# A change to a kernel

A Trainium2 kernel in raw Bass. Each change is traced through the code before it is run; then its result is given, and at the end why.

## The kernel

This version passes the check below. Parts that the changes do not touch are left out, as marked.

~~~python
from contextlib import ExitStack
import numpy as np
import concourse.bass as bass
from concourse import mybir
ALU = mybir.AluOpType
ACT = mybir.ActivationFunctionType
AX = mybir.AxisListType
F32 = mybir.dt.float32
F16 = mybir.dt.float16
BF16 = mybir.dt.bfloat16
I32 = mybir.dt.int32
P = 128
GATES = 3
R, Z, C = range(GATES)
STEPS = 16
LOW = 1024.0
PLOW = 2048.0
FP16_MAX = 65504.0
LEAD = 9
FILL = 40
def moe_gru_kernel(nc, x, cond, gate_w, gate_b, time_w, time_b, ew1, eb1, ew2, eb2, sw1, sb1, sw2, sb2,
                   w_z, u_z, c_z, b_z, w_r, u_r, c_r, b_r, w_h, u_h, c_h, b_h, branch_mask, out):
    B, T, D = x.shape
    E, _, H = ew1.shape
    BR = E + 1
    KC = D // P
    TC = P
    CH = T // TC
    COLS = TC * B
    HALF = COLS // 2
    BODIES = TC // STEPS
    HT = H // P
    SC = STEPS * B
    ST = KC * B
    THIRD = T // 3
    assert HT == BODIES and KC == 2 and B == 2 and D == 2 * P
    w_in = [w_r, w_z, w_h]
    u_in = [u_r, u_z, u_h]
    c_in = [c_r, c_z, c_h]
    b_in = [b_r, b_z, b_h]
    products = [(g, m, k) for g in range(GATES) for m in range(KC) for k in range(KC)]
    windows = [(2, 1), (3, 0), (3, 1), (4, 0), (4, 1), (6, 0), (6, 1), (7, 0), (7, 1), (9, 0), (9, 1), (10, 0)]
    TAIL_PRODUCTS = {w: (p,) for w, p in zip(windows, products)}
    pieces = [(g, m, b) for g in range(GATES) for m in range(KC) for b in range(B)]
    TAIL_PIECES = {t: [] for t in (4, 5, 8, 9, 10, 11, 12, 13)}
    for t, p in zip((4, 4, 5, 5, 8, 8, 9, 10, 11, 11, 12, 13), pieces):
        TAIL_PIECES[t].append(p)
    ROW_B1, ROW_BG, ROW_COND = 0, BR * HT, BR * HT + GATES * KC
    ROWS = ROW_COND + B * KC
    ctx = ExitStack()
    with ctx:
        def sb(name, shape, dt=F32):
            return ctx.enter_context(nc.sbuf_tensor(name, shape, dt))
        def pb(name):
            return ctx.enter_context(nc.psum_tensor(name, [P, 512], F32))
        def sem(name):
            return ctx.enter_context(nc.semaphore(name))
        x_rows = sb("x_rows", [P, CH, B, D])
        feat = sb("feat", [P, KC, T * B])
        gate_scale = sb("gate_scale", [P, 2, T * B])
        expert_w = sb("expert_w", [P, BR, B])
# ... lines 62 to 64 left out
        up_w = sb("up_w", [P, BR, KC, P])
        down_w = sb("down_w", [P, BR, D])
        hidden = sb("hidden", [P, 2, COLS])
        bias1_now = sb("bias1_now", [P, BR])
# ... lines 69 to 105 left out
        before = sb("before", [B, E, E])
# ... lines 107 to 110 left out
        P_HI, P_LO, A_HI, A_LO, Q_HI, Q_LO, H_HI, H_LO = range(8)
        tanh_out = sb("tanh_out", [P, GATES, ST])
        st = sb("st", [P, 9, ST])
        PP, V, VV, A, AA, ZZ, QQ, HK, HH = range(9)
        gate_ps = [pb("r_ps"), pb("z_ps"), pb("c_ps")]
        up_ps = [pb("up0_ps"), pb("up1_ps")]
        y_ps = pb("y_ps")
# ... lines 118 to 142 left out
        scales_made = sem("scales_made")
        up_in = [sem(f"up_in{e}") for e in range(BR)]
        down_in = [sem(f"down_in{e}") for e in range(BR)]
        up_done = sem("up_done")
        down_done = sem("down_done")
        gelu_done = sem("gelu_done")
        scaled = sem("scaled")
        bias1_ready = sem("bias1_ready")
# ... lines 151 to 158 left out
        state = sem("state")
        body_h = sem("body_h")
        body_added = sem("body_added")
        h_unscaled = sem("h_unscaled")
        turned = sem("turned")
        turned_copied = sem("turned_copied")
        out_written = sem("out_written")
        PARTS_STEP, STATE_STEP = 8, 9
        block = ctx.enter_context(nc.Block())
        @block.sync
        def _(sp):
            for i in range(CH):
                sp.dma_start(x_rows[:, i, :, :],
                             x[:, i * P:(i + 1) * P, :].rearrange("b p d -> p b d")).then_inc(x_in[i], 16)
            sp.sem_inc(up_done, BR)
            sp.sem_inc(down_done, BR)
            sp.sem_inc(out_written, 2 * 16)
            def load_tile(c, j):
                units = c * (BODIES * BR) + j * BR
                for e in range(BR):
                    w1 = ew1[e, :, :] if e < E else sw1
                    w2 = ew2[e, :, :] if e < E else sw2
                    sp.wait_ge(up_done, units + (e + 1))
                    sp.dma_start(up_w[:, e, :, :],
                                 w1.rearrange("(k p) n -> p k n", p=P)[:, :, bass.ds(j * P, P)]
                                 ).then_inc(up_in[e], 16)
                    sp.wait_ge(down_done, units + (e + 1))
                    sp.dma_start(down_w[:, e, :], w2[bass.ds(j * P, P), :]).then_inc(down_in[e], 16)
            def store_body(n):
                sp.wait_ge(turned_copied, n + 2)
                for b in range(B):
                    sp.dma_start(out[b, bass.ds(n * STEPS, STEPS), :], out_rows[b:SC:B, :]
                                 ).then_inc(out_written, 16)
            lag = LEAD + 2
            with sp.Fori(0, lag // BODIES) as c:
                with sp.Fori(0, BODIES) as j:
                    load_tile(c, j)
            with sp.Fori(0, lag % BODIES) as j:
                load_tile(lag // BODIES, j)
            with sp.Fori(lag % BODIES, BODIES) as j:
                load_tile(lag // BODIES, j)
                store_body(j + (lag // BODIES * BODIES - lag))
            with sp.Fori(lag // BODIES + 1, CH) as c:
                with sp.Fori(0, BODIES) as j:
                    load_tile(c, j)
                    store_body(c * BODIES + j - lag)
            with sp.Fori(CH * BODIES - lag, CH * BODIES) as n:
                store_body(n)
            sp.wait_ge(out_written, (CH * BODIES + 1) * 2 * 16)
        @block.gpsimd
        def _(pool):
            pool.memset(ones[:, :], 1.0).then_inc(ident_made, 1)
            pool.memset(ident[:, :], 0.0).then_inc(pool_chain, 1)
            pool.wait_ge(pool_chain, 1)
            pool.affine_select(out=ident[:, :], in_=ident[:, :], compare_op=ALU.not_equal, fill=1.0,
                               base=0, pattern=[[-1, P]], channel_multiplier=1).then_inc(ident_made, 1)
            pool.wait_ge(ident_made, 2)
            pool.tensor_copy(ident16[:, :], ident[:, :]).then_inc(ident_made, 1)
            pool.wait_ge(umax_local, 1)
            pool.partition_all_reduce(uall[:, :], umax[:, :], P,
                                      bass.bass_isa.ReduceOp.max).then_inc(umax_shared, 1)
            pool.sem_inc(split_ready, 1)
            pool.memset(out_feat[:, :, :], 0.0).then_inc(body_added, 1)
            CHAIN0, PER_SPLIT = 1, 3
            def wait_apart(semaphore, value):
                pool.wait_ge(semaphore, value)
                pool.sem_inc(pool_passed, 1)
            def split(c, j):
                n = c * BODIES + j
                chain = n * PER_SPLIT + CHAIN0
                src = xpart[:, :, bass.ds(j * SC, SC)]
                if isinstance(j, int) and j == 0:
                    pool.wait_ge(xp_ready, (c + 1) * (GATES * KC * B) + 1)
                wait_apart(injected, n + 1)
                pool.tensor_copy(xsplit[:, 0, :, :], src).then_inc(pool_chain, 1)
                wait_apart(pool_chain, chain + 1)
                pool.tensor_tensor(xrest[:, :, :], src, xsplit[:, 0, :, :],
                                   ALU.subtract).then_inc(pool_chain, 1)
                wait_apart(pool_chain, chain + 2)
                pool.tensor_copy(xsplit[:, 1, :, :], xrest[:, :, :]).then_inc(pool_chain, 1)
                pool.wait_ge(pool_chain, chain + 3)
                pool.tensor_tensor(xsplit[:, 2, :, :], xrest[:, :, :], xsplit[:, 1, :, :],
                                   ALU.subtract).then_inc(split_ready, 1)
            def add_body(c, j):
                n = c * BODIES + j
                wait_apart(body_h, n + 1)
                pool.tensor_scalar(h_true[:, :, :], h_body[:, :, :], w_scale[:, :], None, ALU.mult
                                   ).then_inc(h_unscaled, 1)
                wait_apart(h_unscaled, n + 1)
                wait_apart(turned, n + 1)
                pool.tensor_tensor(out_feat[:, :, :], h_true[:, :, :],
                                   feat[:, :, bass.ds(c * COLS + j * SC, SC)], ALU.add
                                   ).then_inc(body_added, 1)
            split(0, 0)
            with pool.Fori(0, CH - 1) as c:
                with pool.Fori(0, BODIES - 1) as j:
                    split(c, j + 1)
                    add_body(c, j)
                split(c + 1, 0)
                add_body(c, BODIES - 1)
            with pool.Fori(0, BODIES - 1) as j:
                split(CH - 1, j + 1)
                add_body(CH - 1, j)
            add_body(CH - 1, BODIES - 1)
        @block.scalar
        def _(act):
            b1_rows = eb1.rearrange("e (t p) -> e t p", p=P)
            small_count = 0
            for e in range(BR):
                src = b1_rows[e, :, :] if e < E else sb1.rearrange("(t p) -> t p", p=P)
                act.dma_start(small_rows[ROW_B1 + e * HT:ROW_B1 + (e + 1) * HT, :], src).then_inc(small_in, 16)
            for g in range(GATES):
# ... lines 271 to 284 left out
            act.dma_start(mask_rows[:, :], branch_mask).then_inc(mats_in, 16)
            act.sem_inc(gelu_done, 1)
            act.sem_inc(xp_ready, 1)
            act.wait_ge(cols_copied, 1)
            act.activation(cond_tanh[:, :], small_cols[:, ROW_COND:ROW_COND + B * KC], ACT.Tanh,
                           scale=0.5).then_inc(silu_tanh, 1)
            act.wait_ge(logits_shifted, 1)
            act.activation(score[:, :], logit[:, :], ACT.Exp).then_inc(exp_made, 1)
            def gelu_half(c, j, e, half):
                units = (c * BODIES + j) * BR
                if half == 0:
                    if e == 0:
                        act.wait_ge(bias1_ready, c * BODIES + j + 1)
                    act.wait_ge(up_done, units + (BR + e + 1))
                    if e != 1:
                        act.wait_ge(down_done, units + (BR if e == 0 else BR + e - 1))
                cols = slice(half * HALF, (half + 1) * HALF)
                act.activation(hidden[:, e % 2, cols], up_ps[e % 2][:, cols], ACT.Gelu_apprx_tanh,
                               bias=bias1_now[:, e:e + 1]).then_inc(gelu_done, 1)
            def gate_tanh(t, g):
                act.wait_ge(preact, t * GATES + g + 1)
                act.activation(tanh_out[:, g, :].rearrange("p (m b) -> p m b", b=B),
                               gate_v[g][:, :, t, :], ACT.Tanh,
                               scale=1.0 if g == C else 0.5).then_inc(act_done, 1)
            def input_part(c, g, m, b):
                if m == 0 and b == 0:
                    act.wait_ge(xp_done, c * GATES + (g + 1))
                    if g == 0:
                        act.wait_ge(split_ready, c * BODIES + 1)
                act.activation(
                    xpart[:, g * KC + m, :].rearrange("p (t b) -> p t b", b=B)[:, :, b],
                    xp_ps[g % 2][:, m * COLS:(m + 1) * COLS].rearrange("p (t b) -> p t b", b=B)[:, :, b],
                    ACT.Identity, bias=gate_bias[:, g, m, b:b + 1]).then_inc(xp_ready, 1)
            def copy_rows(n):
                act.wait_ge(out_written, n * (2 * 16))
                act.wait_ge(turned, n + 1)
                act.activation(out_rows[:, :], rows_ps[0:SC, 0:D], ACT.Copy).then_inc(turned_copied, 1)
            def gru_body(c, j, ffn=None, tail=None):
                for t in range(STEPS):
                    for g in range(GATES):
                        gate_tanh(t, g)
                    e, phase = divmod(t, 3)
                    if ffn and e < BR and phase < 2:
                        gelu_half(*ffn, e, phase)
                    if t == 2:
                        copy_rows(c * BODIES + j)
                    if tail is not None:
                        for piece in TAIL_PIECES.get(t, ()):
                            input_part(tail, *piece)
                act.drain()
                act.sem_inc(preact, -STEPS * GATES)
            def feed_forward(c, j):
                for e in range(BR):
                    for half in range(2):
                        gelu_half(c, j, e, half)
            with act.Fori(0, BODIES) as j:
                feed_forward(0, j)
            for pieces in TAIL_PIECES.values():
                for piece in pieces:
                    input_part(0, *piece)
            feed_forward(1, 0)
            with act.Fori(0, CH - 2) as c:
                with act.Fori(0, BODIES - 1) as j:
                    gru_body(c, j, ffn=(c + 1, j + 1))
                gru_body(c, BODIES - 1, ffn=(c + 2, 0), tail=c + 1)
            with act.Fori(0, BODIES - 1) as j:
                gru_body(CH - 2, j, ffn=(CH - 1, j + 1))
            gru_body(CH - 2, BODIES - 1, tail=CH - 1)
            with act.Fori(0, BODIES) as j:
                gru_body(CH - 1, j)
            copy_rows(CH * BODIES)
        @block.vector
        def _(dve):
            chain = [0]
            def link(ins):
                chain[0] += 1
                ins.then_inc(setup_chain, 1)
                dve.wait_ge(setup_chain, chain[0])
            dve.memset(before[:, :, :], 0.0)
            dve.memset(parts[:, :, :, :], 0.0).then_inc(part_ready, PARTS_STEP)
            dve.memset(h_body[:, :, :], 0.0)
            link(dve.memset(picked[:, :], 1.0))
            dve.memset(st[:, :, :], 0.0).then_inc(state, STATE_STEP)
            for e in range(1, E):
                dve.memset(before[:, e, 0:e], 1.0)
            link(dve.memset(gate_scale[:, :, :], 0.0))
            dve.wait_ge(rows_turned, 1)
            dve.tensor_copy(small_cols[:, :], y_ps[:, 0:ROWS]).then_inc(cols_copied, 1)
            for i in range(CH):
                dve.wait_ge(x_turned, i + 1)
                dve.tensor_copy(feat[:, :, i * COLS:(i + 1) * COLS].rearrange("p k (t b) -> p k b t", b=B),
                                xp_ps[i % 2][:, :].rearrange("p (k b t) -> p k b t", k=KC, b=B)
                                ).then_inc(x_copied, 1)
            dve.wait_ge(x_copied, CH)
            dve.wait_ge(mats_in, 16 * 16)
            link(dve.tensor_reduce(umax[:, :], uf[:, :, :, :].rearrange("p g k n -> p (g k n)"), AX.X,
                                   ALU.max, apply_absolute_value=True))
            dve.tensor_scalar(umax[:, :], umax[:, :], 2.0 ** -100, None, ALU.max).then_inc(umax_local, 1)
            dve.wait_ge(umax_shared, 1)
            link(dve.tensor_scalar(w_scale[:, :].bitcast(I32), uall[:, :].bitcast(I32), 0x7F800000, None,
# ... lines 385 to 403 left out
            link(dve.scalar_tensor_tensor(cond_silu[:, :], cond_tanh[:, :], 1.0,
                                          small_cols[:, ROW_COND:ROW_COND + B * KC], ALU.add, ALU.mult))
            dve.tensor_scalar(cond_silu[:, :], cond_silu[:, :], 0.5, None, ALU.mult).then_inc(silu_made, 1)
            for s, (lo, hi) in enumerate(((0, THIRD), (THIRD, 2 * THIRD), (2 * THIRD, T))):
                last = dve.tensor_reduce(
# ... lines 409 to 451 left out
            dve.tensor_tensor(branch_rows[:, :].rearrange("e (t b) -> e t b", b=B),
                              mask_rows[:, :].unsqueeze(2).broadcast_to([BR, T, B]),
                              y_ps[0:BR, 16:16 + B].unsqueeze(1).broadcast_to([BR, T, B]), ALU.mult
                              ).then_inc(scales_made, 1)
            dve.wait_ge(scales_made, 1)
            def bias1(c, j):
                dve.wait_ge(gelu_done, (c * BODIES + j) * (2 * BR) + 1)
                src = small_cols[:, 0:BR * HT].rearrange("p (e t) -> p e t", e=BR)
                dve.tensor_scalar(bias1_now[:, :].unsqueeze(2), src[:, :, bass.ds(j, 1)], 1.0, None,
                                  ALU.mult).then_inc(bias1_ready, 1)
            def scale_half(c, j, e, half):
                dve.wait_ge(gelu_done, (c * BODIES + j) * (2 * BR) + (2 * e + half + 2))
                cols = hidden[:, e % 2, half * HALF:(half + 1) * HALF]
                if e in (1, 2):
                    w = gate_scale[:, e - 1, bass.ds(c * COLS + half * HALF, HALF)]
                    dve.tensor_tensor(cols, cols, w, ALU.mult).then_inc(scaled, 1)
                else:
                    v = cols.rearrange("p (t b) -> p t b", b=B)
                    w = expert_w[:, e, :].unsqueeze(1).broadcast_to([P, HALF // B, B])
                    dve.tensor_tensor(v, v, w, ALU.mult).then_inc(scaled, 1)
            def residual(c, quarter):
                if quarter == 0:
                    dve.wait_ge(down_done, (c + 1) * (BODIES * BR) + BR)
                k, half = divmod(quarter, 2)
                here = feat[:, k, bass.ds(c * COLS + half * HALF, HALF)]
                at = k * COLS + half * HALF
                dve.tensor_tensor(here, y_ps[:, at:at + HALF], here, ALU.add).then_inc(feat_ready, 1)
            def gru_body(c, j, ffn=None, tail=None):
                n = c * BODIES + j
                for t in range(STEPS):
# ... lines 482 to 491 left out
                    dve.wait_ge(state, s0)
                    dve.scalar_tensor_tensor(p(P_HI), tr, 1.0, s(HH), ALU.add, ALU.mult).then_inc(part_ready, 1)
                    dve.scalar_tensor_tensor(s(PP), tr, 1.0, s(HK), ALU.add, ALU.mult).then_inc(state, 1)
                    dve.wait_ge(state, s0 + 1)
                    dve.scalar_tensor_tensor(p(P_LO), p(P_HI), -PLOW, s(PP), ALU.mult, ALU.add
                                             ).then_inc(part_ready, 1)
                    if ffn and t == 0:
                        bias1(*ffn)
                    dve.wait_ge(act_done, gate0 + 2)
                    dve.scalar_tensor_tensor(s(VV), tz, 1.0, s(HK), ALU.add, ALU.mult).then_inc(state, 1)
                    dve.scalar_tensor_tensor(s(V), tz, 1.0, s(HH), ALU.add, ALU.mult).then_inc(state, 1)
                    dve.tensor_scalar(s(ZZ), tz, 1.0, half_s[:, :], ALU.add, ALU.mult).then_inc(state, 1)
                    dve.wait_ge(state, s0 + 3)
                    dve.tensor_tensor(p(A_HI), prev, s(V), ALU.subtract).then_inc(part_ready, 1)
                    dve.scalar_tensor_tensor(s(AA), s(VV), -LOW / PLOW, s(HK), ALU.mult, ALU.add
                                             ).then_inc(state, 1)
                    dve.tensor_tensor(s(A), prev, s(V), ALU.subtract).then_inc(state, 1)
# ... lines 509 to 512 left out
                    dve.tensor_tensor(p(Q_HI), s(ZZ), tc, ALU.mult).then_inc(part_ready, 1)
                    dve.scalar_tensor_tensor(s(QQ), tc, LOW, s(ZZ), ALU.mult, ALU.mult).then_inc(state, 1)
                    dve.wait_ge(state, s0 + 7)
                    dve.scalar_tensor_tensor(p(Q_LO), p(Q_HI), -LOW, s(QQ), ALU.mult, ALU.add
                                             ).then_inc(part_ready, 1)
                    dve.scalar_tensor_tensor(p(H_HI), s(QQ), 1.0 / LOW, s(A), ALU.mult, ALU.add
                                             ).then_inc(part_ready, 1)
                    dve.tensor_tensor(s(HK), s(QQ), s(AA), ALU.add).then_inc(state, 1)
                    if t == 0:
                        dve.wait_ge(body_added, n + 1)
                    last_h = dve.scalar_tensor_tensor(now, s(QQ), 1.0 / LOW, s(A), ALU.mult, ALU.add)
                    if t == STEPS - 1:
                        last_h.then_inc(body_h, 1)
                    dve.wait_ge(state, s0 + 8)
                    dve.scalar_tensor_tensor(p(H_LO), p(H_HI), -LOW, s(HK), ALU.mult, ALU.add
                                             ).then_inc(part_ready, 1)
                    dve.tensor_scalar(s(HH), s(HK), 0.5 / LOW, None, ALU.mult).then_inc(state, 1)
                    if tail is not None and t < 2:
                        residual(tail, 2 * t)
                        residual(tail, 2 * t + 1)
                    e, phase = divmod(t, 3)
                    if ffn and e < E and phase < 2:
                        scale_half(*ffn, e, phase)
                dve.drain()
                dve.sem_inc(act_done, -STEPS * GATES)
                dve.sem_inc(state, -STEPS * STATE_STEP)
            def feed_forward(c, j):
                bias1(c, j)
                for e in range(E):
                    for half in range(2):
                        scale_half(c, j, e, half)
            with dve.Fori(0, BODIES) as j:
                feed_forward(0, j)
            for quarter in range(4):
                residual(0, quarter)
            feed_forward(1, 0)
            with dve.Fori(0, CH - 2) as c:
                with dve.Fori(0, BODIES - 1) as j:
                    gru_body(c, j, ffn=(c + 1, j + 1))
                gru_body(c, BODIES - 1, ffn=(c + 2, 0), tail=c + 1)
            with dve.Fori(0, BODIES - 1) as j:
                gru_body(CH - 2, j, ffn=(CH - 1, j + 1))
            gru_body(CH - 2, BODIES - 1, tail=CH - 1)
# ... lines 556 to 558 left out
        def _(pe):
# ... lines 560 to 562 left out
            pe.wait_ge(small_in, 16 * (BR + GATES + 1))
            pe.transpose(y_ps[:, 0:ROWS], small_rows[0:ROWS, :], ident[0:ROWS, 0:ROWS]).then_inc(rows_turned, 1)
            for i in range(CH):
                pe.wait_ge(x_in[i], 16)
                if i >= 2:
                    pe.wait_ge(x_copied, i - 1)
                for k in range(KC):
                    for b in range(B):
                        at = (k * B + b) * P
                        last = pe.transpose(xp_ps[i % 2][:, at:at + P], x_rows[:, i, b, k * P:(k + 1) * P],
                                            ident[:, :])
                last.then_inc(x_turned, 1)
            pe.wait_ge(mats_in, 16 * 16)
            pe.wait_ge(cols_copied, 1)
            cond_v = small_cols[:, ROW_COND:ROW_COND + B * KC].rearrange("p (b k) -> p k b", k=KC)
            for g in range(GATES):
                for m in range(KC):
                    at = (g * KC + m) * B
                    for k in range(KC):
                        last = mm(y_ps[:, at:at + B], cf[:, g, k, m * P:(m + 1) * P], cond_v[:, k, :],
                                  start=(g == 0 and m == 0 and k == 0), stop=(k == KC - 1),
                                  skip_group_check=True)
            last.then_inc(gbias_summed, 1)
            pe.wait_ge(silu_made, 1)
            silu_v = cond_silu[:, :].rearrange("p (b k) -> p k b", k=KC)
# ... lines 588 to 597 left out
            mm(y_ps[0:B, 2 * E:3 * E], ones[0:1, 0:B], bias_row[:, 2 * E:3 * E], start=False, stop=True,
               skip_group_check=True).then_inc(logits_made, 1)
            pe.wait_ge(spread_made, 1)
            mm(y_ps[:, 0:BR * B], ones[0:B, :], spread[:, :, :].rearrange("q e b -> q (e b)"),
               start=True, stop=True, skip_group_check=True)
            mm(y_ps[0:BR, 16:16 + B], picked[:, :], ident[0:B, 0:B], start=False, stop=True,
               skip_group_check=True).then_inc(weights_shared, 1)
            def output_bias(c):
                for m in range(KC):
                    mm(y_ps[:, m * COLS:(m + 1) * COLS], bias2_rows[:, m * P:(m + 1) * P],
                       branch_rows[:, bass.ds(c * COLS, COLS)],
                       start=(m == 0), stop=False, skip_group_check=True)
            def up(c, j, e, k):
                n = c * BODIES + j
                if k == 0:
                    pe.wait_ge(up_in[e], (n + 1) * 16)
                    if e != 1:
                        pe.wait_ge(gelu_done, n * (2 * BR) + (1 if e == 0 else 2 * e - 1))
                last = mm(up_ps[e % 2][:, 0:COLS], up_w[:, e, k, :], feat[:, k, bass.ds(c * COLS, COLS)],
                          start=(k == 0), stop=(k == KC - 1), skip_group_check=True)
                if k == KC - 1:
                    last.then_inc(up_done, 1)
            def down(c, j, e, m):
                n = c * BODIES + j
                if m == 0:
                    pe.wait_ge(down_in[e], (n + 1) * 16)
                    if e < E:
                        pe.wait_ge(scaled, n * (2 * E) + (2 * e + 2))
                    else:
                        pe.wait_ge(gelu_done, (n + 1) * (2 * BR) + 1)
                last = mm(y_ps[:, m * COLS:(m + 1) * COLS], down_w[:, e, m * P:(m + 1) * P], hidden[:, e % 2, :],
                          start=False, stop=(m == KC - 1), skip_group_check=True)
                if m == KC - 1:
                    last.then_inc(down_done, 1)
            def gate_input(c, g, m, k):
                if m == 0 and k == 0:
                    if g == 0:
                        pe.wait_ge(feat_ready, (c + 1) * 4)
                    else:
                        pe.wait_ge(xp_ready, c * (GATES * KC * B) + (g - 1) * (KC * B) + 1)
                last = mm(xp_ps[g % 2][:, m * COLS:(m + 1) * COLS], wx[:, g, k, m * P:(m + 1) * P],
                          feat[:, k, bass.ds(c * COLS, COLS)], start=(m == 0 and k == 0),
                          stop=(k == KC - 1), skip_group_check=True)
                if m == KC - 1 and k == KC - 1:
                    last.then_inc(xp_done, 1)
            def turn_body(n):
                pe.wait_ge(body_added, n + 1)
                for k in range(KC):
                    last = pe.transpose(rows_ps[0:SC, k * P:(k + 1) * P], out_feat[:, k, :], ident[:, :])
                last.then_inc(turned, 1)
            def inject(g, last_of_body):
                for i in range(3):
                    last = mm(gate_ps[g][:, 0:KC * SC], ident16[:, :],
                              xsplit[:, i, g * KC:(g + 1) * KC, :].rearrange("p k n -> p (k n)"),
                              start=(i == 0), stop=(i == 2), skip_group_check=True)
                if last_of_body:
                    last.then_inc(injected, 1)
            def recur(g, t, part, weights, stop=False):
                for m in range(KC):
                    for k in range(KC):
                        for i, w in enumerate(weights):
                            last = mm(gate_ps[g][:, m * SC + t * B:m * SC + t * B + FILL],
                                      w[:, g, k, m * P:(m + 1) * P], parts[:, part, k, :], start=False,
                                      stop=stop and k == KC - 1 and i == len(weights) - 1,
                                      skip_group_check=True)
                return last
            BOTH, DOWNED = (u_high, u_mid), (u_low,)
            def gap_work(c, j, t, window, ffn, tail):
                if t == 1 and window == 1:
                    turn_body(c * BODIES + j)
                if tail is not None and t == 2 and window == 0 and ffn:
                    pe.wait_ge(feat_ready, (tail + 1) * 4)
                    output_bias(tail + 1)
                e, phase = divmod(t, 3)
                if ffn and e < BR:
                    if phase == 0:
                        up(*ffn, e, window)
                    if phase == 2:
                        down(*ffn, e, window)
                if tail is not None:
                    for product in TAIL_PRODUCTS.get((t, window), ()):
                        gate_input(tail, *product)
            def gru_body(c, j, ffn=None, tail=None):
                n = c * BODIES + j
                for t in range(STEPS):
                    before_n = t * PARTS_STEP
                    if t == 0:
# ... lines 685 to 692 left out
                    pe.wait_ge(part_ready, before_n + (Q_LO + 1))
                    recur(R, t, Q_LO, DOWNED, stop=True).then_inc(preact, 1)
                    if t == 0:
                        inject(Z, False)
# ... lines 697 to 699 left out
                    pe.wait_ge(part_ready, before_n + (H_LO + 1))
                    recur(Z, t, H_LO, DOWNED, stop=True).then_inc(preact, 1)
                    gap_work(c, j, t, 0, ffn, tail)
                    pe.wait_ge(part_ready, before_n + (PARTS_STEP + P_HI + 1))
                    recur(C, t, P_HI, BOTH)
                    pe.wait_ge(part_ready, before_n + (PARTS_STEP + P_LO + 1))
                    recur(C, t, P_LO, DOWNED, stop=True).then_inc(preact, 1)
                    gap_work(c, j, t, 1, ffn, tail)
                pe.drain()
                pe.sem_inc(part_ready, -STEPS * PARTS_STEP)
            def feed_forward(c, j):
                for e in range(BR + 1):
                    for k in range(KC):
                        if e < BR:
                            up(c, j, e, k)
                    for m in range(KC):
                        if e > 0:
                            down(c, j, e - 1, m)
            pe.wait_ge(scales_made, 1)
            output_bias(0)
            with pe.Fori(0, BODIES) as j:
                feed_forward(0, j)
            pe.wait_ge(feat_ready, 4)
            output_bias(1)
# ... lines 724 to 737 left out
_INS = ['x', 'cond_1024', 'L0_cond_gate_w', 'L0_cond_gate_b', 'L0_cond_time_w', 'L0_cond_time_b',
# ... lines 739 to 742 left out
def kernel(**inputs):
# ... lines 744 to 753 left out
    args = [nc.dram_tensor(name, a.shape, mybir.dt.from_np(a.dtype), kind="ExternalInput").ap()
            for name, a in arrays.items()]
    out = nc.dram_tensor("out", (b, t, d), F32, kind="ExternalOutput").ap()
# ... lines 757 to 760 left out
~~~

## The check

Each version is built for the chip and then run in the instruction-level simulator with its race detector on. The run must end, and the outputs must be finite and agree with the reference within bounds. A version can fail by a data race, a semaphore race, a deadlock, NaN or inf, wrong values, a read of memory that it has not written, or a refusal by the build. The simulator fills memory that was never written with NaN and refuses most reads of bytes that still belong to an earlier tile.

## Change 1, to the kernel above

~~~diff
--- before.py
+++ after.py
@@ -38,12 +38,25 @@
     u_in = [u_r, u_z, u_h]
     c_in = [c_r, c_z, c_h]
     b_in = [b_r, b_z, b_h]
+    UP, DOWN = "up", "down"
+    order = [(UP, 0), (UP, 1)]
+    for e in range(2, BR):
+        order += [(DOWN, e - 2), (UP, e)]
+    order += [(DOWN, BR - 2), (DOWN, BR - 1)]
+    units = [(kind, e, unit) for kind, e in order for unit in range(4)]
+    FFN_UNITS = {}
+    for t in range(STEPS):
+        for window in range(2):
+            FFN_UNITS[t, window] = [units.pop(0) for _ in range(2 if t % 2 == 0 and window == 0 else 1)]
+    assert not units
+    GELU_STEPS = {t + window: e for (t, window), some in FFN_UNITS.items()
+                  for kind, e, unit in some if kind == UP and unit == 3}
     products = [(g, m, k) for g in range(GATES) for m in range(KC) for k in range(KC)]
-    windows = [(2, 1), (3, 0), (3, 1), (4, 0), (4, 1), (6, 0), (6, 1), (7, 0), (7, 1), (9, 0), (9, 1), (10, 0)]
+    windows = [(4, 1), (5, 0), (5, 1), (6, 0), (6, 1), (7, 0), (7, 1), (8, 0), (9, 1), (10, 0), (10, 1), (11, 0)]
     TAIL_PRODUCTS = {w: (p,) for w, p in zip(windows, products)}
     pieces = [(g, m, b) for g in range(GATES) for m in range(KC) for b in range(B)]
-    TAIL_PIECES = {t: [] for t in (4, 5, 8, 9, 10, 11, 12, 13)}
-    for t, p in zip((4, 4, 5, 5, 8, 8, 9, 10, 11, 11, 12, 13), pieces):
+    TAIL_PIECES = {t: [] for t in (6, 7, 8, 9, 10, 11, 12, 13)}
+    for t, p in zip((6, 6, 7, 8, 9, 9, 10, 10, 11, 12, 13, 13), pieces):
         TAIL_PIECES[t].append(p)
     ROW_B1, ROW_BG, ROW_COND = 0, BR * HT, BR * HT + GATES * KC
     ROWS = ROW_COND + B * KC
@@ -165,6 +178,15 @@
         out_written = sem("out_written")
         PARTS_STEP, STATE_STEP = 8, 9
         block = ctx.enter_context(nc.Block())
+        def scale_tile(engine, c, e, half=None):
+            at, width = (0, COLS) if half is None else (half * HALF, HALF)
+            cols = hidden[:, e % 2, at:at + width]
+            if e in (1, 2):
+                w = gate_scale[:, e - 1, bass.ds(c * COLS + at, width)]
+            else:
+                cols = cols.rearrange("p (t b) -> p t b", b=B)
+                w = expert_w[:, e, :].unsqueeze(1).broadcast_to([P, width // B, B])
+            engine.tensor_tensor(cols, cols, w, ALU.mult).then_inc(scaled, 2 if half is None else 1)
         @block.sync
         def _(sp):
             for i in range(CH):
@@ -244,18 +266,31 @@
                 wait_apart(body_h, n + 1)
                 pool.tensor_scalar(h_true[:, :, :], h_body[:, :, :], w_scale[:, :], None, ALU.mult
                                    ).then_inc(h_unscaled, 1)
-                wait_apart(h_unscaled, n + 1)
+                wait_apart(h_unscaled, n + 2)
                 wait_apart(turned, n + 1)
                 pool.tensor_tensor(out_feat[:, :, :], h_true[:, :, :],
                                    feat[:, :, bass.ds(c * COLS + j * SC, SC)], ALU.add
                                    ).then_inc(body_added, 1)
+            def scale_tiles(c, j):
+                for e in range(E):
+                    wait_apart(gelu_done, (c * BODIES + j) * (2 * BR) + (2 * e + 3))
+                    scale_tile(pool, c, e)
+            pool.wait_ge(scales_made, 1)
             split(0, 0)
-            with pool.Fori(0, CH - 1) as c:
+            with pool.Fori(0, CH - 2) as c:
                 with pool.Fori(0, BODIES - 1) as j:
                     split(c, j + 1)
+                    scale_tiles(c + 1, j + 1)
                     add_body(c, j)
+                scale_tiles(c + 2, 0)
                 split(c + 1, 0)
                 add_body(c, BODIES - 1)
+            with pool.Fori(0, BODIES - 1) as j:
+                split(CH - 2, j + 1)
+                scale_tiles(CH - 1, j + 1)
+                add_body(CH - 2, j)
+            split(CH - 1, 0)
+            add_body(CH - 2, BODIES - 1)
             with pool.Fori(0, BODIES - 1) as j:
                 split(CH - 1, j + 1)
                 add_body(CH - 1, j)
@@ -290,17 +325,17 @@
                            scale=0.5).then_inc(silu_tanh, 1)
             act.wait_ge(logits_shifted, 1)
             act.activation(score[:, :], logit[:, :], ACT.Exp).then_inc(exp_made, 1)
-            def gelu_half(c, j, e, half):
+            def gelu_ready(c, j, e):
                 units = (c * BODIES + j) * BR
-                if half == 0:
-                    if e == 0:
-                        act.wait_ge(bias1_ready, c * BODIES + j + 1)
-                    act.wait_ge(up_done, units + (BR + e + 1))
-                    if e != 1:
-                        act.wait_ge(down_done, units + (BR if e == 0 else BR + e - 1))
-                cols = slice(half * HALF, (half + 1) * HALF)
+                if e == 0:
+                    act.wait_ge(bias1_ready, c * BODIES + j + 1)
+                act.wait_ge(up_done, units + (BR + e + 1))
+                if e != 1:
+                    act.wait_ge(down_done, units + (BR if e == 0 else BR + e - 1))
+            def gelu(e, half=None):
+                cols = slice(0, COLS) if half is None else slice(half * HALF, (half + 1) * HALF)
                 act.activation(hidden[:, e % 2, cols], up_ps[e % 2][:, cols], ACT.Gelu_apprx_tanh,
-                               bias=bias1_now[:, e:e + 1]).then_inc(gelu_done, 1)
+                               bias=bias1_now[:, e:e + 1]).then_inc(gelu_done, 2 if half is None else 1)
             def gate_tanh(t, g):
                 act.wait_ge(preact, t * GATES + g + 1)
                 act.activation(tanh_out[:, g, :].rearrange("p (m b) -> p m b", b=B),
@@ -323,10 +358,10 @@
                 for t in range(STEPS):
                     for g in range(GATES):
                         gate_tanh(t, g)
-                    e, phase = divmod(t, 3)
-                    if ffn and e < BR and phase < 2:
-                        gelu_half(*ffn, e, phase)
-                    if t == 2:
+                    if ffn and t in GELU_STEPS:
+                        gelu_ready(*ffn, GELU_STEPS[t])
+                        gelu(GELU_STEPS[t])
+                    if t == 5:
                         copy_rows(c * BODIES + j)
                     if tail is not None:
                         for piece in TAIL_PIECES.get(t, ()):
@@ -335,8 +370,9 @@
                 act.sem_inc(preact, -STEPS * GATES)
             def feed_forward(c, j):
                 for e in range(BR):
+                    gelu_ready(c, j, e)
                     for half in range(2):
-                        gelu_half(c, j, e, half)
+                        gelu(e, half)
             with act.Fori(0, BODIES) as j:
                 feed_forward(0, j)
             for pieces in TAIL_PIECES.values():
@@ -363,6 +399,7 @@
             dve.memset(before[:, :, :], 0.0)
             dve.memset(parts[:, :, :, :], 0.0).then_inc(part_ready, PARTS_STEP)
             dve.memset(h_body[:, :, :], 0.0)
+            dve.sem_inc(h_unscaled, 1)
             link(dve.memset(picked[:, :], 1.0))
             dve.memset(st[:, :, :], 0.0).then_inc(state, STATE_STEP)
             for e in range(1, E):
@@ -459,16 +496,6 @@
                 src = small_cols[:, 0:BR * HT].rearrange("p (e t) -> p e t", e=BR)
                 dve.tensor_scalar(bias1_now[:, :].unsqueeze(2), src[:, :, bass.ds(j, 1)], 1.0, None,
                                   ALU.mult).then_inc(bias1_ready, 1)
-            def scale_half(c, j, e, half):
-                dve.wait_ge(gelu_done, (c * BODIES + j) * (2 * BR) + (2 * e + half + 2))
-                cols = hidden[:, e % 2, half * HALF:(half + 1) * HALF]
-                if e in (1, 2):
-                    w = gate_scale[:, e - 1, bass.ds(c * COLS + half * HALF, HALF)]
-                    dve.tensor_tensor(cols, cols, w, ALU.mult).then_inc(scaled, 1)
-                else:
-                    v = cols.rearrange("p (t b) -> p t b", b=B)
-                    w = expert_w[:, e, :].unsqueeze(1).broadcast_to([P, HALF // B, B])
-                    dve.tensor_tensor(v, v, w, ALU.mult).then_inc(scaled, 1)
             def residual(c, quarter):
                 if quarter == 0:
                     dve.wait_ge(down_done, (c + 1) * (BODIES * BR) + BR)
@@ -495,8 +522,6 @@
                     dve.wait_ge(state, s0 + 1)
                     dve.scalar_tensor_tensor(p(P_LO), p(P_HI), -PLOW, s(PP), ALU.mult, ALU.add
                                              ).then_inc(part_ready, 1)
-                    if ffn and t == 0:
-                        bias1(*ffn)
                     dve.wait_ge(act_done, gate0 + 2)
                     dve.scalar_tensor_tensor(s(VV), tz, 1.0, s(HK), ALU.add, ALU.mult).then_inc(state, 1)
                     dve.scalar_tensor_tensor(s(V), tz, 1.0, s(HH), ALU.add, ALU.mult).then_inc(state, 1)
@@ -518,21 +543,24 @@
                     dve.scalar_tensor_tensor(p(H_HI), s(QQ), 1.0 / LOW, s(A), ALU.mult, ALU.add
                                              ).then_inc(part_ready, 1)
                     dve.tensor_tensor(s(HK), s(QQ), s(AA), ALU.add).then_inc(state, 1)
-                    if t == 0:
-                        dve.wait_ge(body_added, n + 1)
-                    last_h = dve.scalar_tensor_tensor(now, s(QQ), 1.0 / LOW, s(A), ALU.mult, ALU.add)
-                    if t == STEPS - 1:
-                        last_h.then_inc(body_h, 1)
+                    def keep_h():
+                        return dve.scalar_tensor_tensor(now, s(QQ), 1.0 / LOW, s(A), ALU.mult, ALU.add)
+                    if t > 0:
+                        last_h = keep_h()
+                        if t == STEPS - 1:
+                            last_h.then_inc(body_h, 1)
                     dve.wait_ge(state, s0 + 8)
                     dve.scalar_tensor_tensor(p(H_LO), p(H_HI), -LOW, s(HK), ALU.mult, ALU.add
                                              ).then_inc(part_ready, 1)
                     dve.tensor_scalar(s(HH), s(HK), 0.5 / LOW, None, ALU.mult).then_inc(state, 1)
-                    if tail is not None and t < 2:
-                        residual(tail, 2 * t)
-                        residual(tail, 2 * t + 1)
-                    e, phase = divmod(t, 3)
-                    if ffn and e < E and phase < 2:
-                        scale_half(*ffn, e, phase)
+                    if t == 0:
+                        dve.wait_ge(h_unscaled, n + 1)
+                        keep_h()
+                    if ffn and t == 1:
+                        bias1(*ffn)
+                    if tail is not None:
+                        for quarter in ((0,), (1,), (2, 3))[t] if t < 3 else ():
+                            residual(tail, quarter)
                 dve.drain()
                 dve.sem_inc(act_done, -STEPS * GATES)
                 dve.sem_inc(state, -STEPS * STATE_STEP)
@@ -540,7 +568,8 @@
                 bias1(c, j)
                 for e in range(E):
                     for half in range(2):
-                        scale_half(c, j, e, half)
+                        dve.wait_ge(gelu_done, (c * BODIES + j) * (2 * BR) + (2 * e + half + 2))
+                        scale_tile(dve, c, e, half)
             with dve.Fori(0, BODIES) as j:
                 feed_forward(0, j)
             for quarter in range(4):
@@ -607,27 +636,31 @@
                     mm(y_ps[:, m * COLS:(m + 1) * COLS], bias2_rows[:, m * P:(m + 1) * P],
                        branch_rows[:, bass.ds(c * COLS, COLS)],
                        start=(m == 0), stop=False, skip_group_check=True)
-            def up(c, j, e, k):
+            def up_ready(c, j, e):
                 n = c * BODIES + j
-                if k == 0:
-                    pe.wait_ge(up_in[e], (n + 1) * 16)
-                    if e != 1:
-                        pe.wait_ge(gelu_done, n * (2 * BR) + (1 if e == 0 else 2 * e - 1))
-                last = mm(up_ps[e % 2][:, 0:COLS], up_w[:, e, k, :], feat[:, k, bass.ds(c * COLS, COLS)],
-                          start=(k == 0), stop=(k == KC - 1), skip_group_check=True)
-                if k == KC - 1:
+                pe.wait_ge(up_in[e], (n + 1) * 16)
+                if e != 1:
+                    pe.wait_ge(gelu_done, n * (2 * BR) + (1 if e == 0 else 2 * e - 1))
+            def up(c, e, k, half=None):
+                at, width = (0, COLS) if half is None else (half * HALF, HALF)
+                last = mm(up_ps[e % 2][:, at:at + width], up_w[:, e, k, :],
+                          feat[:, k, bass.ds(c * COLS + at, width)],
+                          start=(k == 0 and at == 0), stop=(k == KC - 1), skip_group_check=True)
+                if k == KC - 1 and half != 0:
                     last.then_inc(up_done, 1)
-            def down(c, j, e, m):
+            def down_ready(c, j, e):
                 n = c * BODIES + j
-                if m == 0:
-                    pe.wait_ge(down_in[e], (n + 1) * 16)
-                    if e < E:
-                        pe.wait_ge(scaled, n * (2 * E) + (2 * e + 2))
-                    else:
-                        pe.wait_ge(gelu_done, (n + 1) * (2 * BR) + 1)
-                last = mm(y_ps[:, m * COLS:(m + 1) * COLS], down_w[:, e, m * P:(m + 1) * P], hidden[:, e % 2, :],
+                pe.wait_ge(down_in[e], (n + 1) * 16)
+                if e < E:
+                    pe.wait_ge(scaled, n * (2 * E) + (2 * e + 2))
+                else:
+                    pe.wait_ge(gelu_done, (n + 1) * (2 * BR) + 1)
+            def down(e, m, half=None):
+                at, width = (0, COLS) if half is None else (half * HALF, HALF)
+                last = mm(y_ps[:, m * COLS + at:m * COLS + at + width], down_w[:, e, m * P:(m + 1) * P],
+                          hidden[:, e % 2, at:at + width],
                           start=False, stop=(m == KC - 1), skip_group_check=True)
-                if m == KC - 1:
+                if m == KC - 1 and half != 0:
                     last.then_inc(down_done, 1)
             def gate_input(c, g, m, k):
                 if m == 0 and k == 0:
@@ -665,15 +698,20 @@
             def gap_work(c, j, t, window, ffn, tail):
                 if t == 1 and window == 1:
                     turn_body(c * BODIES + j)
-                if tail is not None and t == 2 and window == 0 and ffn:
+                if tail is not None and t == 3 and window == 0 and ffn:
                     pe.wait_ge(feat_ready, (tail + 1) * 4)
                     output_bias(tail + 1)
-                e, phase = divmod(t, 3)
-                if ffn and e < BR:
-                    if phase == 0:
-                        up(*ffn, e, window)
-                    if phase == 2:
-                        down(*ffn, e, window)
+                if ffn:
+                    if t == 0 and window == 0:
+                        up_ready(*ffn, 0)
+                    for kind, e, unit in FFN_UNITS[t, window]:
+                        if kind == UP:
+                            up(ffn[0], e, unit % 2, unit // 2)
+                        else:
+                            down(e, unit % 2, unit // 2)
+                    for kind, e, unit in FFN_UNITS.get((t + window, 1 - window), ()):
+                        if unit == 0:
+                            (up_ready if kind == UP else down_ready)(*ffn, e)
                 if tail is not None:
                     for product in TAIL_PRODUCTS.get((t, window), ()):
                         gate_input(tail, *product)
@@ -709,12 +747,14 @@
                 pe.sem_inc(part_ready, -STEPS * PARTS_STEP)
             def feed_forward(c, j):
                 for e in range(BR + 1):
-                    for k in range(KC):
-                        if e < BR:
-                            up(c, j, e, k)
-                    for m in range(KC):
-                        if e > 0:
-                            down(c, j, e - 1, m)
+                    if e < BR:
+                        up_ready(c, j, e)
+                        for k in range(KC):
+                            up(c, e, k)
+                    if e > 0:
+                        down_ready(c, j, e - 1)
+                        for m in range(KC):
+                            down(e - 1, m)
             pe.wait_ge(scales_made, 1)
             output_bias(0)
             with pe.Fori(0, BODIES) as j:
~~~

### Trace

1. Hunks in order.
- Tables: `FFN_UNITS`, `GELU_STEPS`; shifted `windows` and `TAIL_PIECES`.
- `scale_tile`: `hidden`, `gate_scale`, `expert_w`, `scaled`.
- Pool: `h_unscaled` wait becomes n + 2; `scale_tiles`; loops split; wait on `scales_made`.
- ACT: `gelu_ready`/`gelu`, `gelu_done` +2; `copy_rows` at t 5.
- DVE: `h_unscaled` +1; `scale_half` gone; `bias1` at t 1; late `keep_h` at t 0; residual over t 0 to 2.
- PE: halves for `up`/`down`; waits in `up_ready`/`down_ready`; `output_bias` at t 3.

2. Table size. Even steps hold 3 units and odd ones 2, so 16 steps hold 40. `order` has 2·BR entries of 4 units, so `assert not units` needs BR = 5, E = 4. The old code fitted `divmod(t, 3)` with e < BR in 16 steps, also consistent with 5; the build-time inputs are not printed, but nothing contradicts it. The placement is U0 (0,0)–(1,0), U1 (1,1)–(2,1), D0 (3,0)–(4,0), U2 (4,1)–(6,0), D1 (6,0)–(7,1), U3 (8,0)–(9,0), D2 (9,1)–(10,1), U4 (11,0)–(12,0), D3 (12,1)–(14,0), D4 (14,0)–(15,1). `GELU_STEPS` is {1:0, 3:1, 6:2, 9:3, 12:4}.

3. Does every unit 0 have its ready call? The lookup `(t + window, 1 - window)` is the next window. U1 is readied at (1,0), D0 at (2,1), U2 at (4,0), D1 at (5,1), U3 at (7,1), D2 at (9,0), U4 at (10,1), D3 at (12,0), D4 at (13,1). U0 has `if t == 0 and window == 0`. All nine plus one are covered, each before its first matmul.

4. PSUM halves of `up`. Unit 0 is k 0, half 0 with `start=(k == 0 and at == 0)`; unit 2 is k 0, half 1 without start. The Trainium skill's PSUM page says the starting matmul clears the bits of the whole 2 KiB bank, so unit 2 finds clear bits and overwrites, and unit 3 adds. `half != 0` posts `up_done` once, at unit 3. `down` always adds onto `output_bias`, and its last unit (m 1, half 1) posts once. The split closes without stale sums.

5. Counts of `gelu_done`, base 10n + 1. Gelu e brings it to 10n + 2e + 3, which `scale_tiles` waits for. `up_ready` e = 2 wants 10n + 3, gelu 0; D4 wants 10(n + 1) + 1. `bias1` wants 10n + 1, every older gelu. Increments of 2 skip no needed threshold.

6. Who scales, and are two engines' increments of `scaled` ordered? DVE does tiles 0 to 8, reaching 72. Pool begins with tile 9, (1,1), after gelu 0 of it; that gelu waits `down_done` for all of tile 8, whose downs waited for 72. Pool then brings 74, what D0 of tile 9 wants (9·8 + 2). Middle: chunk c body 7 takes `scale_tiles(c + 2, 0)`, matching `ffn=(c + 2, 0)`. Last: the second loop covers (CH-1, 1..7); body (CH-2, 7) has no FFN and Pool no scaling. Counts agree, and PE saw 72 before any Pool increment.

7. `hidden` hazards. Gelu e waits for down e - 2 in `gelu_ready`, Pool waits for gelu, the down waits for Pool. Pool's operands are fp32 in SBUF, legal for it, with equal shapes [P, 128, 2] or [P, 256]. `pool.wait_ge(scales_made, 1)` follows DVE's setup; printed setup needs Pool only for instructions issued above that wait.

8. Deadlock through Pool's queue? In body n it runs `split` (injected early in body n), then scaling, then `add_body` at body end. Body 7 scales first, and `split(c + 1, 0)` waits for tail pieces that end at step 13; the gelus it scales end at step 9. No piece waits for that split: `input_part` wants `split_ready` (c + 1)·8 + 1 for tail c + 1, posted by split (c, 7) in body 6. No cycle.

9. ACT step 1 waits for `bias1_ready`, posted by DVE at the end of its t 1. DVE needs only the tanh C that ACT issued before. U0 ends at (1,0), before C of t 1. Gelu 2 at step 6 needs D0 (4,0), gelu 3 D1 (7,1) by step 9, gelu 4 D2 (10,1) by step 12. These waits point backwards.

10. `h_unscaled`: DVE posts 1; Pool's body k raises it to k + 2. Pool's wait n + 2 is its own result. DVE's wait n + 1 at body n means body n - 1's `h_body` read is finished; for n = 0 its own increment serves. Pool's first increment follows `body_h`, which follows that wait, so no other increment meets it. Dropping `body_added` loses nothing visible: `out_feat` is Pool's and PE's, and residual writes chunk c + 1 while Pool reads chunk c.

11. Late `keep_h` now follows the `HH` increment. Is the t 1 read of it unfenced? `prev` is first used after `dve.wait_ge(state, s0 + 3)`, posted by V of t 1, issued after `keep_h` on a strict FIFO queue. `s(A)` and `s(QQ)` are rewritten later still. The lines defining `now`, `prev` and `s0` are left out; the printed order suffices.

12. Residual against `y_ps`. Quarters fall at t 0, 1, 2; PE at (3,0) waits `feat_ready` (tail + 1)·4 before `output_bias`, and D0 at (3,0) follows in the same call. DVE's t 2 needs nothing from PE's t 3, and `down_done` for quarter 0 was reached in body 6. No bank overlap or cycle.

13. Tail input. g 0 products end at (6,0), pieces at 6, 6, 7, 8; g 1 runs (6,1)–(8,0), pieces 9, 9, 10, 10; g 2 starts (9,1), needing g 0's four pieces, and ends (11,0), pieces 11 to 13. Each precedes its waiter.

14. `copy_rows` at 5: where does `rows_ps` live? That line is left out, and eight banks seem taken. If it shares `xp_ps[1]`, the first g 1 write is at (6,1), after P_HI of step 6, which needs ACT's step 6 tanh, behind the copy. If it shares `up1_ps`, U3 at (8,0) is later too. The next `turn_body` follows `body_h`, hence ACT step 15. For `out_written`, store n - 2 follows load n + 9, whose last wait is D4 of body n - 1, before step 5 of body n.

15. No fault found. The riskiest new access is the delayed t 0 write of `h_body`, closed by `dve.wait_ge(h_unscaled, n + 1)` and V's `state` increment; next is the aliased `rows_ps` copy, whose placement is unseen. The forecast is a pass.

Verdict before the run: it passes the check (chance of passing: 83 in 100).

### Result

The version passed the check.

## Why change 1 passed

A near version deadlocked:

~~~text
DeadlockException: Deadlock detected!
simulate(): machine quiescent with 16 timeline(s) still parked — deadlock:
  core 0 I-1025: parked on SemWait { wait: SyncWait { sync_type: semaphore, id: 150, ant_name: Some("preact"), wait_mode: sem_ge_imm, wait_value: Some(3), wait_reg: None }, receive_overhead_ns: 8 }
  core 0 I-1950: parked on SemWait { wait: SyncWait { sync_type: semaphore, id: 151, ant_name: Some("act_done"), wait_mode: sem_ge_imm, wait_value: Some(3), wait_reg: None }, receive_overhead_ns: 7 }
[cut]
~~~

From that version to this one (the hunks that bear on the fault; 7 others are left out):

~~~diff
--- before.py
+++ after.py
@@ -40,7 +40,16 @@
     b_in = [b_r, b_z, b_h]
     UP, DOWN = "up", "down"
-    order = [(UP, 0), (UP, 1), (DOWN, 0), (UP, 2), (DOWN, 1), (UP, 3), (DOWN, 2), (DOWN, 3)]
-    SLOTS = [(kind, e, unit) for kind, e in order for unit in range(4)]
-    GELU_STEPS = {SLOTS.index((UP, e, 2 * half + 1)) // 2 + 1: (e, half) for e in range(4) for half in range(2)}
+    order = [(UP, 0), (UP, 1)]
+    for e in range(2, BR):
+        order += [(DOWN, e - 2), (UP, e)]
+    order += [(DOWN, BR - 2), (DOWN, BR - 1)]
+    units = [(kind, e, unit) for kind, e in order for unit in range(4)]
+    FFN_UNITS = {}
+    for t in range(STEPS):
+        for window in range(2):
+            FFN_UNITS[t, window] = [units.pop(0) for _ in range(2 if t % 2 == 0 and window == 0 else 1)]
+    assert not units
+    GELU_STEPS = {t + window: e for (t, window), some in FFN_UNITS.items()
+                  for kind, e, unit in some if kind == UP and unit == 3}
     products = [(g, m, k) for g in range(GATES) for m in range(KC) for k in range(KC)]
     windows = [(4, 1), (5, 0), (5, 1), (6, 0), (6, 1), (7, 0), (7, 1), (8, 0), (9, 1), (10, 0), (10, 1), (11, 0)]
@@ -688,19 +699,18 @@
                 if t == 1 and window == 1:
                     turn_body(c * BODIES + j)
-                if tail is not None and t == 4 and window == 0 and ffn:
+                if tail is not None and t == 3 and window == 0 and ffn:
                     pe.wait_ge(feat_ready, (tail + 1) * 4)
                     output_bias(tail + 1)
                 if ffn:
-                    slot = 2 * t + window
-                    kind, e, unit = SLOTS[slot]
-                    if slot == 0:
-                        up_ready(*ffn, e)
-                    if kind == UP:
-                        up(ffn[0], e, unit % 2, unit // 2)
-                    else:
-                        down(e, unit % 2, unit // 2)
-                    if unit == 3 and slot + 1 < len(SLOTS):
-                        kind, e, _ = SLOTS[slot + 1]
-                        (up_ready if kind == UP else down_ready)(*ffn, e)
+                    if t == 0 and window == 0:
+                        up_ready(*ffn, 0)
+                    for kind, e, unit in FFN_UNITS[t, window]:
+                        if kind == UP:
+                            up(ffn[0], e, unit % 2, unit // 2)
+                        else:
+                            down(e, unit % 2, unit // 2)
+                    for kind, e, unit in FFN_UNITS.get((t + window, 1 - window), ()):
+                        if unit == 0:
+                            (up_ready if kind == UP else down_ready)(*ffn, e)
                 if tail is not None:
                     for product in TAIL_PRODUCTS.get((t, window), ()):
~~~

The riskiest point is the unit count per body. The `up_done`, `down_done` and `gelu_done` waits assume `BR` experts per tile: `bias1` and `up_ready(*ffn, 0)` both want `gelu_done` at n * (2 * BR) + 1.

The passing version builds `order` from `range(2, BR)` and closes with `assert not units`. Its 32 windows hold 40 units, or ten entries, so `BR` is 5 and E is 4. Every body with `ffn` then issues five ups, five gelus and five downs.

The near version hard-coded experts 0 to 3, so expert 4 was never issued in a body, while the setup `feed_forward`, which loops over `BR` in both printed versions, still ran five. Tiles 0 to 8 bring `gelu_done` to 91. Tile 9, run in body 0, adds 8 and ends at 99. Tile 10 in body 1 wants 101.

PE likely stops there, in `gap_work` at t 0, window 0, after Z and before `recur(C, ...)`. Its parked line is cut. The printed ones fit: ACT parked on `preact` at 3 is the tanh of C at t 0, and `act_done` at 3 is DVE behind it.

The deciding rule comes from the code: a cumulative wait must not exceed the increments that can be issued before it. The deadlock is the simulator's result; no chip run is shown.

The trace in hindsight. The forecast was right. Steps 2, 3 and 5 decided it: 40 units, all ten ready calls, and `gelu_done` at base 10n + 1. Step 9's "DVE needs only the tanh C" is false: before its `bias1` post DVE also waits for `h_unscaled`, for `gelu_done` at 10n + 1 and, in a tail body, for `down_done`; earlier bodies supply all three. Step 14 rests on a left-out line and a guess about `rows_ps`; its `up1_ps` case names U3 but omits U1 at (1,1) to (2,1), which comes before the copy at step 5. Step 11 relied on left-out definitions, and the extra `pool_passed` increments were not examined. The pass settles these doubts for the simulator only.

To carry over. When work per loop body is regrouped into a table, check that the table issues as many units of each kind as the cumulative semaphore waits assume per body, by running the second body's first wait with numbers.
